# A change to a kernel

A Trainium2 kernel in raw Bass. Each change is traced through the code before it is run; then its result is given, and at the end why.

## The inputs

The reference program's inputs, by name, type and shape:

~~~text
x: float32 [32, 56, 256]
ctx_2048: float32 [32, 1500, 256]
g_xattn: float32 [1]
g_ffn: float32 [1]
L0_xattn_Wq: float32 [256, 256]
L0_xattn_Wk: float32 [256, 256]
L0_xattn_Wv: float32 [256, 256]
L0_ffn_W_gate: float32 [16, 256]
L0_ffn_W_qkv: float32 [768, 256]
~~~

## The kernel

This version passes the check below. Parts that the changes do not touch are left out, as marked.

~~~python
from contextlib import ExitStack
import concourse.bass as bass
from concourse import mybir
F32 = mybir.dt.float32
F32R = mybir.dt.float32r
F16 = mybir.dt.float16
BF16 = mybir.dt.bfloat16
ALU = mybir.AluOpType
ACT = mybir.ActivationFunctionType
AX = mybir.AxisListType
P = 128
B, N, D = 32, 56, 256
M = 1500
H, DH = 32, 8
FH, FD = 16, 16
TILES = 12
MT = M // TILES
PAIRS = B // 2
HALF = 64
IC = D // P
G = 8
TRI = (H + 2) // 3
VW = DH + 1
PAIR_TILES = 2 * TILES
AHEAD_P, AHEAD_T = 3, 5
VB = 6
LN_EPS, RMS_EPS = 1e-5, 1e-6
MASKED = -3.0e38
def gated_attention_kernel(nc, x, ctx_in, g_xattn, g_ffn, wq, wk, wv, w_gate, w_qkv, out):
    with ExitStack() as stack:
        def sb(name, shape, dt=F32):
            return stack.enter_context(nc.sbuf_tensor(name, shape, dt))
        def psum(name, shape):
            return stack.enter_context(nc.psum_tensor(name, shape, F32))
        def sem(name):
            return stack.enter_context(nc.semaphore(name))
        S = psum("S", [P, 4, 512])
        PV = psum("PV", [P, 512])
        Y = psum("Y", [P, 512])
        XC = psum("XC", [P, 512])
        XK = psum("XK", [P, 512])
# ... lines 42 to 63 left out
        CH = 4
# ... lines 65 to 93 left out
        kn3 = sb("kn3", [P, H])
        kr = sb("kr", [P, 2, H])
        kc = sb("kc", [P, 2, H, DH])
        khat = sb("khat", [P, H, DH])
        kp = sb("kp", [P, 2, G, 2, 32], F16)
        kt = sb("kt", [P, G, P], F16)
        q_bd = sb("q_bd", [P, 2, G, 4, N], F16)
        prob = sb("prob", [P, 2, H * N])
        pvs = sb("pvs", [P, 504])
        rden = sb("rden", [P, H])
        rdg = sb("rdg", [P, H])
        att = sb("att", [P, H, DH])
        xn2 = sb("xn2", [P, D])
        xt2 = sb("xt2", [P, IC, P])
        qt2 = sb("qt2", [P, 2, P])
        gmax = sb("gmax", [P, 1])
        gdif = sb("gdif", [P, FH])
        gexp = sb("gexp", [P, FH])
        gsum = sb("gsum", [P, 1])
# ... lines 113 to 137 left out
        q_tr, q_te, q_mm, q_cp, q_sqd, q_msd, q_lnd, q_r0, q_hat, q_hi, q_lo, q_t4, q_done = map(sem, (
            "q_tr", "q_te", "q_mm", "q_cp", "q_sqd", "q_msd", "q_lnd", "q_r0", "q_hat", "q_hi", "q_lo", "q_t4",
            "q_done"))
        ctx_loaded = [sem("ctx_loaded0"), sem("ctx_loaded1")]
        t1_done, cth_ready, ctl_ready, proj_done, sq_done, ms_done, me_done, kln_done, r0_done = map(sem, (
            "t1_done", "cth_ready", "ctl_ready", "proj_done", "sq_done", "ms_done", "me_done", "kln_done",
            "r0_done"))
        newton, khat_done, hi_done, lo_done, t2_done, kt_ready = map(sem, (
            "newton", "khat_done", "hi_done", "lo_done", "t2_done", "kt_ready"))
        y_free = sem("y_free")
        sca_done, scb_done, expa_done, expb_done, qbd_ready = map(sem, (
            "sca_done", "scb_done", "expa_done", "expb_done", "qbd_ready"))
        pv_done, pvs_ready, sel_done, pv_free, den_done, rdg_done, x1_done = map(sem, (
            "pv_done", "pvs_ready", "sel_done", "pv_free", "den_done", "rdg_done", "x1_done"))
        f_xn, f_t1, f_xt, f_proj, f_gate, f_qt = map(sem, (
            "f_xn", "f_t1", "f_xt", "f_proj", "f_gate", "f_qt"))
        f_gdif, f_gexp, f_kv, f_rep, f_t2, f_kst, f_ksb, f_vsb, f_att, f_smax, f_sdif, f_exp = map(sem, (
            "f_gdif", "f_gexp", "f_kv", "f_rep", "f_t2", "f_kst", "f_ksb", "f_vsb", "f_att", "f_smax", "f_sdif",
            "f_exp"))
        f_t3, f_pt, f_y, f_ry, f_out, f_stored = map(sem, ("f_t3", "f_pt", "f_y", "f_ry", "f_out", "f_stored"))
        def ffn_store(sp):
            with sp.Fori(0, PAIRS) as t:
                sp.wait_ge(f_out, t + 1)
                for j in range(2):
                    sp.dma_start(out[bass.ds(t * 2 + j, 1)].rearrange("o n d -> (o n) d"),
                                 xs[HALF * j:HALF * j + N, bass.ds(t, 1)].rearrange("p o d -> p (o d)")
                                 ).then_inc(f_stored, 16)
            sp.wait_ge(f_stored, 16 * B)
        def ffn_gpsimd(pool):
            with pool.Fori(0, PAIRS) as t:
                pool.wait_ge(f_kst, t + 1)
                nc.gpsimd.tensor_tensor(
                    ks_bd[:], ks_t[:].rearrange("p (j o k) -> p j o k", j=2, o=1)[:, :, :, 0:N]
                    .broadcast_to((P, 2, 8, N)),
                    mask8[:].rearrange("p (j h o) -> p j h o", j=1, o=1).broadcast_to((P, 2, 8, N)), ALU.mult
                ).then_inc(f_ksb, 1)
        def norm_estimate(act, which):
            act.wait_ge(ln_ve, which + 1)
            nc.scalar.activation(vln[:, which], ve[:, which], ACT.Ln).then_inc(ln_ln, 1)
            act.wait_ge(ln_ln, which + 1)
            nc.scalar.activation(rst[:, which], vln[:, which], ACT.Exp, scale=-0.5).then_inc(ln_r0, 1)
        def newton_step(dve, y, arg, tmp, base):
            nc.vector.tensor_tensor(tmp, y, y, ALU.mult).then_inc(nw, 1)
            dve.wait_ge(nw, base + 1)
            nc.vector.scalar_tensor_tensor(tmp, tmp, -0.5, arg, ALU.mult, ALU.mult).then_inc(nw, 1)
            dve.wait_ge(nw, base + 2)
            nc.vector.scalar_tensor_tensor(y, tmp, 1.5, y, ALU.add, ALU.mult).then_inc(nw, 1)
            dve.wait_ge(nw, base + 3)
        def layer_norm(dve, which, nw_base):
            for t in range(PAIRS):
                nc.vector.bn_stats(stats[:, which, t], xs[:, t]).then_inc(ln_stat, 1)
            for t in range(PAIRS):
                dve.wait_ge(ln_stat, which * PAIRS + t + 1)
                nc.vector.bn_aggr(mv[:, which, t], stats[:, which, t]).then_inc(ln_agg, 1)
            dve.wait_ge(ln_agg, (which + 1) * PAIRS)
            nc.vector.tensor_scalar(ve[:, which], mv[:, which, :, 1], LN_EPS, None, ALU.add).then_inc(ln_ve, 1)
            dve.wait_ge(ln_r0, which + 1)
            newton_step(dve, rst[:, which], ve[:, which], nt[:, 0:PAIRS], nw_base)
        def normed(dst, which, t):
            tile = bass.ds(t, 1)
            return nc.vector.tensor_scalar(
                dst, xs[:, tile].rearrange("p o d -> p (o d)"), mv[:, which, tile, 0], rst[:, which, tile],
                ALU.subtract, ALU.mult)
        def ffn_scalar(act):
            norm_estimate(act, 1)
            with act.Fori(0, PAIRS) as t:
                act.wait_ge(f_t1, t + 1)
                nc.scalar.copy(xt2[:], x_ctx).then_inc(f_xt, 1)
                act.wait_ge(f_proj, t + 1)
                nc.scalar.copy(qt2[:], XK[:, 0:256].rearrange("p (c m) -> p c m", c=2)).then_inc(f_qt, 1)
                act.wait_ge(f_gdif, t + 1)
                nc.scalar.activation(gexp[:], gdif[:], ACT.Exp).then_inc(f_gexp, 1)
                act.wait_ge(f_t2, t + 1)
                nc.scalar.copy(ks_t[:], XC[:, 256:384]).then_inc(f_kst, 1)
                act.wait_ge(f_sdif, t + 1)
                nc.scalar.activation(pr[:, :, 0:N], sdif[:], ACT.Exp, scale=FD ** -0.5).then_inc(f_exp, 1)
                act.wait_ge(f_t3, t + 1)
                nc.scalar.copy(pt[:].rearrange("p (a h) q -> p a (h q)", a=2), S[:, 2:4]).then_inc(f_pt, 1)
        def ffn_vector(dve):
            dve.wait_ge(x1_done, B)
            layer_norm(dve, 1, 3 + 3 * CH)
            with dve.Fori(0, PAIRS) as t:
                row = xs[:, bass.ds(t, 1)].rearrange("p o d -> p (o d)")
                normed(xn2[:], 1, t).then_inc(f_xn, 1)
                logits = XK[:, 256:256 + FH]
                dve.wait_ge(f_proj, t + 1)
                dve.wait_ge(f_qt, t + 1)
                nc.vector.tensor_reduce(gmax[:], logits, AX.X, ALU.max).then_inc(f_gate, 1)
                dve.wait_ge(f_gate, t * 8 + 1)
                nc.vector.tensor_scalar(gdif[:], logits, gmax[:], None, ALU.subtract).then_inc(f_gdif, 1)
                nc.vector.scalar_tensor_tensor(gkey[:], logits, gmax[:], first[:], ALU.is_equal, ALU.mult
                                               ).then_inc(f_gate, 1)
                dve.wait_ge(f_gate, t * 8 + 2)
                nc.vector.tensor_reduce(gkmax[:], gkey[:], AX.X, ALU.max).then_inc(f_gate, 1)
                dve.wait_ge(f_gate, t * 8 + 3)
                nc.vector.tensor_scalar(pick[:], gkey[:], gkmax[:], None, ALU.is_equal).then_inc(f_gate, 1)
                dve.wait_ge(f_gate, t * 8 + 4)
                nc.vector.tensor_tensor(kvm[:], Y[:].rearrange("p (e h d) -> p e h d", e=2, h=FH),
                                        pick[:].rearrange("p (e h o) -> p e h o", e=1, o=1)
                                        .broadcast_to((P, 2, FH, FD)), ALU.mult).then_inc(f_gate, 1)
                dve.wait_ge(f_gate, t * 8 + 5)
                nc.vector.tensor_reduce(kvs[:], kvm[:].rearrange("p e h d -> p e d h"), AX.X, ALU.add
                                        ).then_inc(f_kv, 1)
                dve.wait_ge(f_kv, t + 1)
                nc.vector.tensor_copy(ks_rep[:], kvs[:, 0:1].broadcast_to((P, 8, FD))).then_inc(f_rep, 1)
                dve.wait_ge(f_gexp, t + 1)
                nc.vector.tensor_reduce(gsum[:], gexp[:], AX.X, ALU.add).then_inc(f_gate, 1)
                dve.wait_ge(f_gate, t * 8 + 6)
                nc.vector.reciprocal(top1[:], gsum[:]).then_inc(f_gate, 1)
                dve.wait_ge(f_gate, t * 8 + 7)
                nc.vector.tensor_scalar(vsh[:], kvs[:, 1], top1[:], None, ALU.mult).then_inc(f_gate, 1)
                dve.wait_ge(f_gate, t * 8 + 8)
                for j in range(2):
                    for h in range(2):
                        tail = nc.vector.tensor_copy(vs_bd[HALF * h:HALF * h + HALF, j, h, 0:FD],
                                                     vsh[HALF * j:HALF * j + HALF])
                tail.then_inc(f_vsb, 1)
                scores = S[:, 0:2, 0:8 * N].rearrange("p c (h k) -> p c h k", h=8)
                dve.wait_ge(f_att, t + 1)
                nc.vector.tensor_reduce(smax[:].rearrange("p (c h) -> p c h", c=2), scores, AX.X, ALU.max
                                        ).then_inc(f_smax, 1)
                dve.wait_ge(f_smax, t + 1)
                nc.vector.tensor_tensor(sdif[:].rearrange("p (c h) k -> p c h k", c=2), scores,
                                        smax[:].rearrange("p (c h o) -> p c h o", c=2, o=1)
                                        .broadcast_to((P, 2, 8, N)), ALU.subtract).then_inc(f_sdif, 1)
                got = PV[:, 0:FH * (FD + 1)].rearrange("p (h c) -> p h c", c=FD + 1)
                dve.wait_ge(f_y, t + 1)
                nc.vector.reciprocal(ry[:], got[:, :, FD]).then_inc(f_ry, 1)
                dve.wait_ge(f_ry, t * 3 + 1)
                nc.vector.tensor_scalar(ry[:], ry[:], tg[:, 1:2], None, ALU.mult).then_inc(f_ry, 1)
                dve.wait_ge(f_ry, t * 3 + 2)
                nc.vector.tensor_tensor(yo[:], got[:, :, 0:FD], ry[:].rearrange("p (h o) -> p h o", o=1)
                                        .broadcast_to((P, FH, FD)), ALU.mult).then_inc(f_ry, 1)
                dve.wait_ge(f_ry, t * 3 + 3)
                nc.vector.tensor_tensor(row, row, yo[:].rearrange("p h d -> p (h d)"), ALU.add).then_inc(f_out, 1)
        def ffn_tensor(pe):
            pe.wait_ge(kt_ready, B * TILES + 1)
            pe.wait_ge(x1_done, B)
            with pe.Fori(0, PAIRS) as t:
                pe.wait_ge(f_xn, t + 1)
                for c in range(IC):
                    tail = nc.tensor.transpose(x_ctx[:, c], xn2[:, c * P:c * P + P], ident[:])
                tail.then_inc(f_t1, 1)
                pe.wait_ge(f_xt, t + 1)
                for c in range(IC):
                    nc.tensor.matmul(XK[:, 256:256 + FH], xt2[:, c], wg_t[:, c], start=(c == 0),
                                     stop=(c == IC - 1))
                for o in range(2):
                    for c in range(IC):
                        nc.tensor.matmul(XK[:, o * P:o * P + P], wqkv_t[:, c, o * P:o * P + P], xt2[:, c],
                                         start=(c == 0), stop=(c == IC - 1))
                for c in range(IC):
                    tail = nc.tensor.matmul(Y[:], xt2[:, c], wqkv_t[:, c, D:3 * D], start=(c == 0),
                                            stop=(c == IC - 1))
                tail.then_inc(f_proj, 1)
                pe.wait_ge(f_rep, t + 1)
                nc.tensor.transpose(XC[:, 256:384], ks_rep[:].rearrange("p h d -> p (h d)"), ident[:]
                                    ).then_inc(f_t2, 1)
                pe.wait_ge(f_qt, t + 1)
                pe.wait_ge(f_ksb, t + 1)
                for c in range(2):
                    for j in range(2):
                        dst = S[HALF * j:HALF * j + HALF, c, 0:8 * N]
                        nc.tensor.matmul(dst, qt2[:, c, HALF * j:HALF * j + HALF],
                                         ks_bd[:, j].rearrange("p h k -> p (h k)"), start=True, stop=False)
                        tail = nc.tensor.matmul(dst, causal[:], spread[:].rearrange("p h k -> p (h k)"),
                                                start=False, stop=True)
                tail.then_inc(f_att, 1)
                pe.wait_ge(f_exp, t + 1)
                for h in range(8):
                    tail = nc.tensor.transpose(S[:, 2 + h // 4, (h % 4) * P:(h % 4 + 1) * P],
                                               pr[:, 2 * h:2 * h + 2].rearrange("p a k -> p (a k)"), ident[:])
                tail.then_inc(f_t3, 1)
                pe.wait_ge(f_pt, t + 1)
                pe.wait_ge(f_vsb, t + 1)
                for h in range(8):
                    for j in range(2):
                        tail = nc.tensor.matmul(
                            PV[HALF * j:HALF * j + HALF, h * 2 * (FD + 1):(h + 1) * 2 * (FD + 1)],
                            pt[:, h, HALF * j:HALF * j + HALF], vs_bd[:, j].rearrange("p h d -> p (h d)"),
                            start=True, stop=True)
                tail.then_inc(f_y, 1)
        block = stack.enter_context(nc.Block())
        N_LOADS = 9
        @block.sync
        def _(sp):
            sp.wait_ge(s_mem, 1)
            for j in range(2):
                sp.dma_start(xs[HALF * j:HALF * j + N], x.rearrange("(p j) n d -> j n p d", j=2)[j]).then_inc(s_ld, 16)
            sp.dma_start(wn_q[:], wq.rearrange("(r p) i -> p r i", p=P)).then_inc(s_ld, 16)
            sp.dma_start(wn_kv[:, 0], wk.rearrange("(r p) i -> p r i", p=P)).then_inc(s_ld, 16)
            sp.dma_start(wn_kv[:, 1], wv.rearrange("(r p) i -> p r i", p=P)).then_inc(s_ld, 16)
            sp.dma_start(wn_qkv[:], w_qkv.rearrange("(r p) i -> p r i", p=P)).then_inc(s_ld, 16)
            sp.dma_start(wn_g[:], w_gate).then_inc(s_ld, 16)
            sp.dma_start(gates[:, 0:1], g_xattn.rearrange("(o a) -> o a", o=1).broadcast_to((P, 1))).then_inc(s_ld, 16)
            sp.dma_start(gates[:, 1:2], g_ffn.rearrange("(o a) -> o a", o=1).broadcast_to((P, 1))).then_inc(s_ld, 16)
            rows = ctx_in.rearrange("b (p t) d -> b p t d", t=TILES)
            for b in range(2):
                sp.dma_start(cx[0:MT, b], rows[b]).then_inc(ctx_loaded[b], 16)
            with sp.Fori(0, PAIRS - 1) as pair:
                for b in range(2):
                    sp.wait_ge(t1_done, pair * PAIR_TILES + TILES * (b + 1))
                    sp.dma_start(cx[0:MT, b], rows[bass.ds(pair * 2 + (2 + b), 1)].rearrange("o p t d -> (o p) t d")
                                 ).then_inc(ctx_loaded[b], 16)
            sp.wait_ge(t1_done, B * TILES - TILES)
            sp.dma_start(cx[0:MT, 0], rows[0]).then_inc(ctx_loaded[0], 16)
            ffn_store(sp)
        @block.gpsimd
        def _(pool):
            nc.gpsimd.memset(c_eps[:], RMS_EPS)
            nc.gpsimd.memset(c_half[:], -0.5)
            nc.gpsimd.memset(c_three[:], 1.5)
            nc.gpsimd.memset(ident[:], 0.0).then_inc(s_id, 1)
            pool.wait_ge(s_id, 1)
            nc.gpsimd.affine_select(out=ident[:], in_=ident[:], compare_op=ALU.not_equal, fill=1.0, base=0,
                                    pattern=[[-1, P]], channel_multiplier=1).then_inc(s_id, 1)
            nc.gpsimd.memset(causal[:], 0.0).then_inc(s_id, 1)
            pool.wait_ge(s_id, 3)
            nc.gpsimd.affine_select(out=causal[:], in_=causal[:], compare_op=ALU.is_ge, fill=MASKED, base=0,
                                    pattern=[[1, HALF]], channel_multiplier=-1).then_inc(s_id, 1)
            def build_q(par, pair):
                src = q_t[:, :, bass.ds(pair, 1), HALF * par:HALF * par + N]
                nc.gpsimd.tensor_tensor(
                    q_bd[:, par], src.rearrange("p g o n -> p g o n").broadcast_to((P, G, 4, N)),
                    mask_q[:].rearrange("p (o h) n -> p o h n", o=1).broadcast_to((P, G, 4, N)),
                    ALU.mult).then_inc(qbd_ready, 1)
            def keys_rsqrt(T, k):
                pool.wait_ge(ms_done, T + 1)
                nc.gpsimd.tensor_tensor(kme[:, k % 2], kms[:, k % 2], c_eps[:], ALU.add).then_inc(me_done, 1)
                pool.wait_ge(me_done, T + 1)
                pool.wait_ge(r0_done, T + 1)
                nc.gpsimd.tensor_tensor(kmh[:], kme[:, k % 2], c_half[:], ALU.mult)
                nc.gpsimd.tensor_tensor(kn1[:], kr0[:, k % 2], kr0[:, k % 2], ALU.mult).then_inc(newton, 1)
                pool.wait_ge(newton, T * 4 + 1)
                nc.gpsimd.tensor_tensor(kn2[:], kn1[:], kmh[:], ALU.mult).then_inc(newton, 1)
                pool.wait_ge(newton, T * 4 + 2)
                nc.gpsimd.tensor_tensor(kn3[:], kn2[:], c_three[:], ALU.add).then_inc(newton, 1)
                pool.wait_ge(newton, T * 4 + 3)
                nc.gpsimd.tensor_tensor(kr[:, k % 2], kn3[:], kr0[:, k % 2], ALU.mult).then_inc(newton, 1)
            pool.wait_ge(s_const, 1)
            pool.wait_ge(q_done, CH)
            build_q(0, 0)
            for k in range(AHEAD_P):
                keys_rsqrt(k, k)
            with pool.Fori(0, PAIRS) as pair:
                T0 = pool.snap(pair * PAIR_TILES)
                for par in range(2):
                    for i in range(TILES):
                        t = par * TILES + i
                        keys_rsqrt(T0 + (t + 3), t + 3)
                        if i == 2:
                            build_q(1 - par, pair + par)
            ffn_gpsimd(pool)
        @block.scalar
        def _(act):
            act.wait_ge(s_ld, 16 * N_LOADS)
            nc.scalar.activation(tg[:], gates[:], ACT.Tanh).then_inc(s_tanh, 1)
            nc.scalar.preload_act_table_set("natural_log_exp_and_others")
            act.wait_ge(s_wt, 1)
            nc.scalar.copy(wq_t[:].rearrange("p c (r o) -> p c r o", r=2),
                           S[:, 2].rearrange("p (c r o) -> p c r o", c=IC, r=2)).then_inc(s_wc, 1)
            for n, bank in enumerate((S[:, 3], Y, XK)):
                nc.scalar.copy(wqkv_t[:, :, n * 256:n * 256 + 256].rearrange("p c (r o) -> p c r o", r=2),
                               bank[:].rearrange("p (c r o) -> p c r o", c=IC, r=2)).then_inc(s_wc, 1)
            nc.scalar.copy(wg_t[:], XC[:, 0:IC * FH].rearrange("p (c o) -> p c o", c=IC)).then_inc(s_wc, 1)
            norm_estimate(act, 0)
            with act.Fori(0, CH) as c:
                act.wait_ge(q_tr, c + 1)
                nc.scalar.copy(xn_t[:].rearrange("p (a u) c m -> p a (u c m)", a=2), S[:, 0:2]).then_inc(q_te, 1)
                act.wait_ge(q_mm, c + 1)
                nc.scalar.activation(q_sq[:].rearrange("p (a h) d -> p a (h d)", a=2), S[:, 2:4], ACT.Square,
                                     scale=DH ** -0.5).then_inc(q_sqd, 1)
                nc.scalar.copy(q_sb[:].rearrange("p (a h) d -> p a (h d)", a=2), S[:, 2:4]).then_inc(q_cp, 1)
                act.wait_ge(q_msd, c + 1)
                nc.scalar.activation(q_ln[:], q_ms[:], ACT.Ln).then_inc(q_lnd, 1)
                act.wait_ge(q_lnd, c + 1)
                nc.scalar.activation(q_r[:], q_ln[:], ACT.Exp, scale=-0.5).then_inc(q_r0, 1)
            def drain_projection(T, k):
                act.wait_ge(proj_done, T + 1)
                nc.scalar.copy(v9[:, k % VB, 0:H * VW].rearrange("p (h c) -> p h c", c=VW)[:, :, 0:DH],
                               Y[:, 256:512].rearrange("p (h d) -> p h d", d=DH))
                y_keys = Y[:, 0:256].rearrange("p (h d) -> p h d", d=DH)
                nc.scalar.activation(ksq[:, k % 2], y_keys, ACT.Square, scale=DH ** -0.5).then_inc(sq_done, 1)
                if k >= 2:
                    act.wait_ge(khat_done, T - 1)
                nc.scalar.copy(kc[:, k % 2], y_keys).then_inc(y_free, 1)
            def context_hi(T, k):
                act.wait_ge(t1_done, T + 1)
                nc.scalar.copy(cth[:, k % 2], x_ctx).then_inc(cth_ready, 1)
            def keys_estimate(T, k):
                act.wait_ge(me_done, T + 1)
                nc.scalar.activation(kln[:, k % 2], kme[:, k % 2], ACT.Ln).then_inc(kln_done, 1)
                act.wait_ge(kln_done, T + 1)
                nc.scalar.activation(kr0[:, k % 2], kln[:, k % 2], ACT.Exp, scale=-0.5).then_inc(r0_done, 1)
            def exps(T, k, half, scores, done):
                act.wait_ge(scores, T + 1)
                dst = prob[0:MT, k % 2, half * 896:half * 896 + 896].rearrange("p (a n) -> p a n", a=2)
                nc.scalar.activation(dst, S[0:MT, 2 * half:2 * half + 2, 0:448], ACT.Exp,
                                     scale=DH ** -0.5).then_inc(done, 1)
            act.wait_ge(q_cp, CH)
            nc.scalar.copy(kln[:, 0], q_ln[:, 0:H]).then_inc(expa_done, 1)
            nc.scalar.copy(kln[:, 1], q_ln[:, 0:H]).then_inc(expb_done, 1)
            context_hi(0, 0)
            for k in range(AHEAD_P):
                context_hi(k + 1, k + 1)
                drain_projection(k, k)
                keys_estimate(k, k)
            context_hi(4, 4)
            with act.Fori(0, PAIRS) as pair:
                T0 = act.snap(pair * PAIR_TILES)
                for par in range(2):
                    for i in range(TILES):
                        t = par * TILES + i
                        T = T0 + t
                        if i < TILES - 1:
                            drain_projection(T + 3, t + 3)
                            exps(T, t, 0, sca_done, expa_done)
                            context_hi(T + 5, t + 5)
                            keys_estimate(T + 3, t + 3)
                            exps(T, t, 1, scb_done, expb_done)
                        else:
                            exps(T, t, 0, sca_done, expa_done)
                            exps(T, t, 1, scb_done, expb_done)
                            act.wait_ge(pv_done, pair * 2 + (par + 1))
                            nc.scalar.copy(pvs[:], PV[:, 0:504]).then_inc(pvs_ready, 1)
                            drain_projection(T + 3, t + 3)
                            context_hi(T + 5, t + 5)
                            keys_estimate(T + 3, t + 3)
            ffn_scalar(act)
        @block.vector
        def _(dve):
            nc.vector.memset(xs[:], 0.0)
            nc.vector.memset(cx[96:P], 0.0).then_inc(s_mem, 1)
            nc.vector.memset(v9[:], 1.0)
            nc.vector.memset(q_t[:, :, PAIRS], 0.0)
            nc.vector.memset(pr[:], 0.0)
            nc.vector.memset(vs_bd[:], 0.0).then_inc(s_vz, 1)
# ... lines 475 to 507 left out
            with dve.Fori(0, CH) as c:
# ... lines 509 to 512 left out
                dve.wait_ge(q_hat, c * 3 + 1)
                nc.vector.tensor_scalar(q_ms[:], q_ms[:], RMS_EPS, None, ALU.add).then_inc(q_msd, 1)
                dve.wait_ge(q_r0, c + 1)
                newton_step(dve, q_r[:], q_ms[:], nt[:], c * 3 + 3)
                dve.wait_ge(q_cp, c + 1)
                nc.vector.tensor_tensor(q_sb[:], q_sb[:], q_r[:].rearrange("p (h o) -> p h o", o=1)
                                        .broadcast_to((P, CH * H, DH)), ALU.mult).then_inc(q_hat, 1)
                dve.wait_ge(q_hat, c * 3 + 2)
                hat = q_sb[:].rearrange("p (g o h) d -> p g o (h d)", o=1, h=4).broadcast_to((P, CH * G, 2, 32))
# ... lines 522 to 529 left out
                tail.then_inc(q_done, 1)
            def context_lo(T, k):
                dve.wait_ge(cth_ready, T + 1)
                nc.vector.tensor_tensor(ctl[:, k % 2], x_ctx, cth[:, k % 2].bitcast(F32), ALU.subtract
                                        ).then_inc(ctl_ready, 1)
            def keys_ms(T, k):
                dve.wait_ge(sq_done, T + 1)
                nc.vector.tensor_reduce(kms[:, k % 2], ksq[:, k % 2], AX.X, ALU.add).then_inc(ms_done, 1)
            def keys_norm(T, k):
                dve.wait_ge(newton, T * 4 + 4)
                nc.vector.tensor_tensor(khat[:], kc[:, k % 2],
                                        kr[:, k % 2].rearrange("p (h o) -> p h o", o=1).broadcast_to((P, H, DH)),
                                        ALU.mult).then_inc(khat_done, 1)
            hat = khat[:].rearrange("p (g h) d -> p g (h d)", h=4)
            def keys_hi(T, k):
                dve.wait_ge(khat_done, T + 1)
                nc.vector.tensor_copy(kp[:, k % 2, :, 0], hat).then_inc(hi_done, 1)
            def keys_lo(T, k):
                dve.wait_ge(hi_done, T + 1)
                nc.vector.tensor_tensor(kp[:, k % 2, :, 1], hat, kp[:, k % 2, :, 0], ALU.subtract
                                        ).then_inc(lo_done, 1)
            def keys_spread(T, k):
                dve.wait_ge(t2_done, T + 1)
                for odd in range(2):
                    for dst in range(2):
                        tail = nc.vector.tensor_copy(
                            kt[HALF * dst:HALF * dst + HALF].rearrange("p (c o) m -> p c o m", o=2)[:, :, odd],
                            x_key[HALF * odd:HALF * odd + HALF])
                tail.then_inc(kt_ready, 1)
            def normalise(par, pair):
                rows = slice(HALF * par, HALF * par + N)
                got = PV[rows, 0:H * VW].rearrange("p (h c) -> p h c", c=VW)
                n = pair * 2 + (par + 1)
                dve.wait_ge(sel_done, n)
                nc.vector.reciprocal(rden[rows], got[:, :, DH]).then_inc(den_done, 1)
                dve.wait_ge(den_done, n)
                nc.vector.tensor_scalar(rdg[rows], rden[rows], tg[rows, 0:1], None, ALU.mult).then_inc(rdg_done, 1)
                dve.wait_ge(rdg_done, n)
                nc.vector.tensor_tensor(att[rows], got[:, :, 0:DH], rdg[rows].rearrange("p (h o) -> p h o", o=1)
                                        .broadcast_to((N, H, DH)), ALU.mult).then_inc(pv_free, 1)
                dve.wait_ge(pv_free, n + 1)
                row = xs[rows, bass.ds(pair, 1)].rearrange("p o d -> p (o d)")
                nc.vector.tensor_tensor(row, row, att[rows].rearrange("p h d -> p (h d)"), ALU.add
                                        ).then_inc(x1_done, 1)
            dve.wait_ge(q_done, CH)
            nc.vector.memset(PV[:], 1.0).then_inc(pv_free, 1)
            dve.wait_ge(s_tanh, 1)
            context_lo(0, 0)
            context_lo(1, 1)
            for k in range(AHEAD_P):
                keys_ms(k, k)
                context_lo(k + 2, k + 2)
                if k < 2:
                    keys_norm(k, k)
                    keys_hi(k, k)
                    keys_lo(k, k)
            keys_spread(0, 0)
            with dve.Fori(0, PAIRS) as pair:
                T0 = dve.snap(pair * PAIR_TILES)
                for par in range(2):
                    for i in range(TILES):
                        t = par * TILES + i
                        T = T0 + t
                        last = i == TILES - 1
                        if not last:
                            keys_ms(T + 3, t + 3)
                        keys_spread(T + 1, t + 1)
                        keys_norm(T + 2, t + 2)
                        if not last:
                            context_lo(T + 5, t + 5)
                        keys_hi(T + 2, t + 2)
                        keys_lo(T + 2, t + 2)
                        if last:
                            keys_ms(T + 3, t + 3)
                            context_lo(T + 5, t + 5)
                            normalise(par, pair)
            ffn_vector(dve)
        @block.tensor
        def _(pe):
            pe.wait_ge(s_id, 4)
            pe.wait_ge(s_ld, 16 * N_LOADS)
            for w in range(2):
                for c in range(IC):
                    for r in range(2):
                        nc.tensor.transpose(S[:, w, (c * 2 + r) * P:(c * 2 + r + 1) * P],
# ... lines 615 to 628 left out
            with pe.Fori(0, CH) as c:
# ... lines 630 to 644 left out
                        tail = nc.tensor.transpose(bank[:].bitcast(F16)[:, g * P:g * P + P],
                                                   q4[:, u, g].rearrange("p a r -> p (a r)"), ident16[:])
                tail.then_inc(q_t4, 1)
                pe.wait_ge(q_done, c + 1)
            def context_transpose(T, k):
                tile = k % TILES
                for c in range(IC):
                    tail = nc.tensor.transpose(x_ctx[:, c], cx[:, (k // TILES) % 2, tile, c * P:c * P + P], ident[:])
                tail.then_inc(t1_done, 1)
            def project(k, part):
                steps = [(a, w, c) for a, w in ((cth, w_hi), (cth, w_lo), (ctl, w_hi)) for c in range(IC)]
                for n, (a, w, c) in list(enumerate(steps))[3 * part:3 * part + 3]:
                    tail = nc.tensor.matmul(Y[:], a[:, k % 2, c], w[:, c].rearrange("p e h d -> p (e h d)"),
                                            start=(n == 0), stop=(n == len(steps) - 1))
                if part:
                    tail.then_inc(proj_done, 1)
            def key_transpose(T, k):
                for c in range(4):
                    tail = nc.tensor.transpose(x_key[:, c], kp[:, k % 2, 2 * c:2 * c + 2].rearrange(
                        "p g a r -> p (g a r)"), ident16[:])
                tail.then_inc(t2_done, 1)
            def score(par, half, done):
                for g in range(4 * half, 4 * half + 4):
                    tail = nc.tensor.matmul(S[:, g // 2, (g % 2) * 4 * N:(g % 2 + 1) * 4 * N], kt[:, g],
                                            q_bd[:, par, g].rearrange("p h n -> p (h n)"), start=True, stop=True)
                tail.then_inc(done, 1)
            def weigh(k, done=None):
                tile = k % TILES
                for j in range(TRI):
                    quad, slot = j % 4, j // 4
                    n = min(3 * N, H * N - 3 * N * j)
                    tail = nc.tensor.matmul(PV[32 * quad:32 * quad + 32, slot * 3 * N:slot * 3 * N + n],
                                            v9[0:MT, k % VB, j * 3 * VW:j * 3 * VW + 32],
                                            prob[0:MT, k % 2, j * 3 * N:j * 3 * N + n],
                                            start=(tile == 0 and slot == 0), stop=(tile == TILES - 1),
                                            skip_group_check=True)
                if done is not None:
                    tail.then_inc(done, 1)
            def select(par):
                for slot in range(3):
                    for a in range(3):
                        dst = PV[HALF * par:HALF * par + N, 0:36 * VW].rearrange("p (s i a c) -> p s a i c", s=3, i=4,
                                                                                a=3)[:, slot, a]
                        tail = nc.tensor.matmul(
                            dst, pvs[:, slot * 3 * N + a * N:slot * 3 * N + a * N + N],
                            ident[:].rearrange("p (i r) -> p i r", r=32)[:, :, a * VW:a * VW + VW],
                            start=True, stop=True)
                tail.then_inc(sel_done, 1)
            pe.wait_ge(ctx_loaded[0], 16)
            context_transpose(0, 0)
            for k in range(AHEAD_P):
                pe.wait_ge(ctl_ready, k + 1)
                context_transpose(k + 1, k + 1)
                if k > 0:
                    pe.wait_ge(y_free, k)
                project(k, 0)
                project(k, 1)
            pe.wait_ge(ctl_ready, 4)
            context_transpose(4, 4)
            pe.wait_ge(lo_done, 1)
            key_transpose(0, 0)
            with pe.Fori(0, PAIRS) as pair:
                T0 = pe.snap(pair * PAIR_TILES)
                for par in range(2):
                    for i in range(TILES):
                        t = par * TILES + i
                        T = T0 + t
                        last = i == TILES - 1
                        if not last:
                            pe.wait_ge(y_free, T + 3)
                            project(t + 3, 0)
                            project(t + 3, 1)
                        if i == 0:
                            pe.wait_ge(qbd_ready, pair * 2 + (par + 1))
                        pe.wait_ge(kt_ready, T + 1)
                        pe.wait_ge(expa_done, T + 1)
                        score(par, 0, sca_done)
                        pe.wait_ge(expb_done, T + 1)
                        score(par, 1, scb_done)
                        if i == TILES - AHEAD_T:
                            pe.wait_ge(ctx_loaded[1 - par], (pair + (1 + par)) * 16)
                        if not last:
                            pe.wait_ge(ctl_ready, T + 5)
                            context_transpose(T + 5, t + 5)
                        pe.wait_ge(lo_done, T + 2)
                        key_transpose(T + 1, t + 1)
                        if i == 1:
                            pe.wait_ge(pv_free, pair * 2 + (par + 1))
                        if i > 0:
                            weigh(t - 1)
                        if last:
                            pe.wait_ge(y_free, T + 3)
                            project(t + 3, 0)
                            pe.wait_ge(expa_done, T + 2)
                            pe.wait_ge(expb_done, T + 2)
                            weigh(t, pv_done)
                            project(t + 3, 1)
                            pe.wait_ge(ctl_ready, T + 5)
                            context_transpose(T + 5, t + 5)
                            pe.wait_ge(pvs_ready, pair * 2 + (par + 1))
                            select(par)
            ffn_tensor(pe)
_INS = ["x", "ctx_2048", "g_xattn", "g_ffn", "L0_xattn_Wq", "L0_xattn_Wk", "L0_xattn_Wv", "L0_ffn_W_gate",
        "L0_ffn_W_qkv"]
def kernel(**inputs):
    import numpy as _np
    import concourse.bacc as _bacc
    from concourse import mybir as _mybir
    from concourse.bass_utils import run_bass_kernel_spmd as _run
    nc = _bacc.Bacc("TRN2", target_bir_lowering=False, num_devices=1)
    arrays, args = {}, []
    for name in _INS:
        a = _np.ascontiguousarray(inputs[name])
        arrays[f"in_{name}_dram"] = a
        args.append(nc.dram_tensor(f"in_{name}_dram", a.shape, _mybir.dt.from_np(a.dtype), kind="ExternalInput").ap())
    args.append(nc.dram_tensor("out_0_dram", (B, N, D), _mybir.dt.float32, kind="ExternalOutput").ap())
# ... lines 761 to 764 left out
~~~

## The check

Each version is built for the chip and then run in the instruction-level simulator with its race detector on. The run must end, and the outputs must be finite and agree with the reference within bounds. A version can fail by a data race, a semaphore race, a deadlock, NaN or inf, wrong values, a read of memory that it has not written, or a refusal by the build. The simulator fills memory that was never written with NaN and refuses most reads of bytes that still belong to an earlier tile. The race detector takes semaphore waits and drains, with what follows from them, as order. Queue order serves between TensorE's matmuls and transposes, except in the row-tile case below; on another engine it does not order a compute instruction's write after an earlier compute instruction's read, whatever the distance. It also counts as data races, when nothing orders them, two engines on one PSUM bank and 32-partition quadrant, reads included; two matmuls from different row tiles of one tiling mode into one bank and quadrant; and two Pool instructions in which different Q7 cores both read or both write the same 16 partitions, the cores being counted from each operand's start partition. A wait on an engine's compute instruction covers its earlier compute instructions. Most reads of SBUF or PSUM bytes last written under another tensor's name are refused, padding included.

## Change 1, to the kernel above

~~~diff
--- before.py
+++ after.py
@@ -100,6 +100,7 @@
         q_bd = sb("q_bd", [P, 2, G, 4, N], F16)
         prob = sb("prob", [P, 2, H * N])
         pvs = sb("pvs", [P, 504])
+        got = sb("got", [P, H * VW])
         rden = sb("rden", [P, H])
         rdg = sb("rdg", [P, H])
         att = sb("att", [P, H, DH])
@@ -149,6 +150,7 @@
             "sca_done", "scb_done", "expa_done", "expb_done", "qbd_ready"))
         pv_done, pvs_ready, sel_done, pv_free, den_done, rdg_done, x1_done = map(sem, (
             "pv_done", "pvs_ready", "sel_done", "pv_free", "den_done", "rdg_done", "x1_done"))
+        att_done = sem("att_done")
         f_xn, f_t1, f_xt, f_proj, f_gate, f_qt = map(sem, (
             "f_xn", "f_t1", "f_xt", "f_proj", "f_gate", "f_qt"))
         f_gdif, f_gexp, f_kv, f_rep, f_t2, f_kst, f_ksb, f_vsb, f_att, f_smax, f_sdif, f_exp = map(sem, (
@@ -377,16 +379,15 @@
             pool.wait_ge(s_const, 1)
             pool.wait_ge(q_done, CH)
             build_q(0, 0)
-            for k in range(AHEAD_P):
+            for k in range(AHEAD_P + 1):
                 keys_rsqrt(k, k)
             with pool.Fori(0, PAIRS) as pair:
                 T0 = pool.snap(pair * PAIR_TILES)
-                for par in range(2):
-                    for i in range(TILES):
-                        t = par * TILES + i
-                        keys_rsqrt(T0 + (t + 3), t + 3)
-                        if i == 2:
-                            build_q(1 - par, pair + par)
+                for k in range(1, PAIR_TILES + 1):
+                    keys_rsqrt(T0 + (k + AHEAD_P), k + AHEAD_P)
+                    if k % TILES == 2:
+                        par = k // TILES
+                        build_q(1 - par, pair + par)
             ffn_gpsimd(pool)
         @block.scalar
         def _(act):
@@ -443,26 +444,24 @@
                 drain_projection(k, k)
                 keys_estimate(k, k)
             context_hi(4, 4)
+            def act_step(T, k, pair):
+                drain_projection(T + 3, k + 3)
+                if k and k % TILES == 0:
+                    act.wait_ge(pv_done, pair * 2 + k // TILES)
+                    nc.scalar.copy(pvs[:], PV[:, 0:504]).then_inc(pvs_ready, 1)
+                exps(T, k, 0, sca_done, expa_done)
+                context_hi(T + 5, k + 5)
+                exps(T, k, 1, scb_done, expb_done)
+                keys_estimate(T + 3, k + 3)
+                if k and k % TILES == 0:
+                    rows = slice(HALF * (k // TILES - 1), HALF * (k // TILES - 1) + N)
+                    act.wait_ge(sel_done, pair * 2 + k // TILES)
+                    nc.scalar.copy(got[rows], PV[rows, 0:H * VW]).then_inc(pv_free, 1)
+            act_step(0, 0, 0)
             with act.Fori(0, PAIRS) as pair:
                 T0 = act.snap(pair * PAIR_TILES)
-                for par in range(2):
-                    for i in range(TILES):
-                        t = par * TILES + i
-                        T = T0 + t
-                        if i < TILES - 1:
-                            drain_projection(T + 3, t + 3)
-                            exps(T, t, 0, sca_done, expa_done)
-                            context_hi(T + 5, t + 5)
-                            keys_estimate(T + 3, t + 3)
-                            exps(T, t, 1, scb_done, expb_done)
-                        else:
-                            exps(T, t, 0, sca_done, expa_done)
-                            exps(T, t, 1, scb_done, expb_done)
-                            act.wait_ge(pv_done, pair * 2 + (par + 1))
-                            nc.scalar.copy(pvs[:], PV[:, 0:504]).then_inc(pvs_ready, 1)
-                            drain_projection(T + 3, t + 3)
-                            context_hi(T + 5, t + 5)
-                            keys_estimate(T + 3, t + 3)
+                for k in range(1, PAIR_TILES + 1):
+                    act_step(T0 + k, k, pair)
             ffn_scalar(act)
         @block.vector
         def _(dve):
@@ -558,19 +557,28 @@
                 tail.then_inc(kt_ready, 1)
             def normalise(par, pair):
                 rows = slice(HALF * par, HALF * par + N)
-                got = PV[rows, 0:H * VW].rearrange("p (h c) -> p h c", c=VW)
+                sums = got[rows].rearrange("p (h c) -> p h c", c=VW)
                 n = pair * 2 + (par + 1)
-                dve.wait_ge(sel_done, n)
-                nc.vector.reciprocal(rden[rows], got[:, :, DH]).then_inc(den_done, 1)
+                dve.wait_ge(pv_free, n + 1)
+                nc.vector.reciprocal(rden[rows], sums[:, :, DH]).then_inc(den_done, 1)
                 dve.wait_ge(den_done, n)
                 nc.vector.tensor_scalar(rdg[rows], rden[rows], tg[rows, 0:1], None, ALU.mult).then_inc(rdg_done, 1)
                 dve.wait_ge(rdg_done, n)
-                nc.vector.tensor_tensor(att[rows], got[:, :, 0:DH], rdg[rows].rearrange("p (h o) -> p h o", o=1)
-                                        .broadcast_to((N, H, DH)), ALU.mult).then_inc(pv_free, 1)
-                dve.wait_ge(pv_free, n + 1)
+                nc.vector.tensor_tensor(att[rows], sums[:, :, 0:DH], rdg[rows].rearrange("p (h o) -> p h o", o=1)
+                                        .broadcast_to((N, H, DH)), ALU.mult).then_inc(att_done, 1)
+                dve.wait_ge(att_done, n)
                 row = xs[rows, bass.ds(pair, 1)].rearrange("p o d -> p (o d)")
                 nc.vector.tensor_tensor(row, row, att[rows].rearrange("p h d -> p (h d)"), ALU.add
                                         ).then_inc(x1_done, 1)
+            def dve_step(T, k, pair):
+                keys_ms(T + 3, k + 3)
+                keys_spread(T + 1, k + 1)
+                keys_norm(T + 2, k + 2)
+                context_lo(T + 5, k + 5)
+                keys_hi(T + 2, k + 2)
+                keys_lo(T + 2, k + 2)
+                if k and k % TILES == 0:
+                    normalise(k // TILES - 1, pair)
             dve.wait_ge(q_done, CH)
             nc.vector.memset(PV[:], 1.0).then_inc(pv_free, 1)
             dve.wait_ge(s_tanh, 1)
@@ -584,25 +592,11 @@
                     keys_hi(k, k)
                     keys_lo(k, k)
             keys_spread(0, 0)
+            dve_step(0, 0, 0)
             with dve.Fori(0, PAIRS) as pair:
                 T0 = dve.snap(pair * PAIR_TILES)
-                for par in range(2):
-                    for i in range(TILES):
-                        t = par * TILES + i
-                        T = T0 + t
-                        last = i == TILES - 1
-                        if not last:
-                            keys_ms(T + 3, t + 3)
-                        keys_spread(T + 1, t + 1)
-                        keys_norm(T + 2, t + 2)
-                        if not last:
-                            context_lo(T + 5, t + 5)
-                        keys_hi(T + 2, t + 2)
-                        keys_lo(T + 2, t + 2)
-                        if last:
-                            keys_ms(T + 3, t + 3)
-                            context_lo(T + 5, t + 5)
-                            normalise(par, pair)
+                for k in range(1, PAIR_TILES + 1):
+                    dve_step(T0 + k, k, pair)
             ffn_vector(dve)
         @block.tensor
         def _(pe):
@@ -651,13 +645,12 @@
                 for c in range(IC):
                     tail = nc.tensor.transpose(x_ctx[:, c], cx[:, (k // TILES) % 2, tile, c * P:c * P + P], ident[:])
                 tail.then_inc(t1_done, 1)
-            def project(k, part):
+            def project(k):
                 steps = [(a, w, c) for a, w in ((cth, w_hi), (cth, w_lo), (ctl, w_hi)) for c in range(IC)]
-                for n, (a, w, c) in list(enumerate(steps))[3 * part:3 * part + 3]:
+                for n, (a, w, c) in enumerate(steps):
                     tail = nc.tensor.matmul(Y[:], a[:, k % 2, c], w[:, c].rearrange("p e h d -> p (e h d)"),
                                             start=(n == 0), stop=(n == len(steps) - 1))
-                if part:
-                    tail.then_inc(proj_done, 1)
+                tail.then_inc(proj_done, 1)
             def key_transpose(T, k):
                 for c in range(4):
                     tail = nc.tensor.transpose(x_key[:, c], kp[:, k % 2, 2 * c:2 * c + 2].rearrange(
@@ -668,7 +661,7 @@
                     tail = nc.tensor.matmul(S[:, g // 2, (g % 2) * 4 * N:(g % 2 + 1) * 4 * N], kt[:, g],
                                             q_bd[:, par, g].rearrange("p h n -> p (h n)"), start=True, stop=True)
                 tail.then_inc(done, 1)
-            def weigh(k, done=None):
+            def weigh(k):
                 tile = k % TILES
                 for j in range(TRI):
                     quad, slot = j % 4, j // 4
@@ -678,8 +671,8 @@
                                             prob[0:MT, k % 2, j * 3 * N:j * 3 * N + n],
                                             start=(tile == 0 and slot == 0), stop=(tile == TILES - 1),
                                             skip_group_check=True)
-                if done is not None:
-                    tail.then_inc(done, 1)
+                if tile == TILES - 1:
+                    tail.then_inc(pv_done, 1)
             def select(par):
                 for slot in range(3):
                     for a in range(3):
@@ -697,52 +690,43 @@
                 context_transpose(k + 1, k + 1)
                 if k > 0:
                     pe.wait_ge(y_free, k)
-                project(k, 0)
-                project(k, 1)
+                project(k)
             pe.wait_ge(ctl_ready, 4)
             context_transpose(4, 4)
             pe.wait_ge(lo_done, 1)
             key_transpose(0, 0)
+            def pe_step(T, k, pair):
+                par = (k // TILES) % 2
+                ends = k > 0 and k % TILES == 0
+                pe.wait_ge(y_free, T + 3)
+                project(k + 3)
+                if ends:
+                    weigh(k - 1)
+                if k % TILES == 0:
+                    pe.wait_ge(qbd_ready, pair * 2 + (k // TILES + 1))
+                pe.wait_ge(kt_ready, T + 1)
+                pe.wait_ge(expa_done, T + 1)
+                score(par, 0, sca_done)
+                pe.wait_ge(expb_done, T + 1)
+                score(par, 1, scb_done)
+                if (k + AHEAD_T) % TILES == 0:
+                    pe.wait_ge(ctx_loaded[1 - par], (pair + (1 + par)) * 16)
+                pe.wait_ge(ctl_ready, T + 5)
+                context_transpose(T + 5, k + 5)
+                if ends:
+                    pe.wait_ge(pvs_ready, pair * 2 + k // TILES)
+                    select(k // TILES - 1)
+                pe.wait_ge(lo_done, T + 2)
+                key_transpose(T + 1, k + 1)
+                if k % TILES == 1:
+                    pe.wait_ge(pv_free, pair * 2 + (k // TILES + 1))
+                if k > 0 and not ends:
+                    weigh(k - 1)
+            pe_step(0, 0, 0)
             with pe.Fori(0, PAIRS) as pair:
                 T0 = pe.snap(pair * PAIR_TILES)
-                for par in range(2):
-                    for i in range(TILES):
-                        t = par * TILES + i
-                        T = T0 + t
-                        last = i == TILES - 1
-                        if not last:
-                            pe.wait_ge(y_free, T + 3)
-                            project(t + 3, 0)
-                            project(t + 3, 1)
-                        if i == 0:
-                            pe.wait_ge(qbd_ready, pair * 2 + (par + 1))
-                        pe.wait_ge(kt_ready, T + 1)
-                        pe.wait_ge(expa_done, T + 1)
-                        score(par, 0, sca_done)
-                        pe.wait_ge(expb_done, T + 1)
-                        score(par, 1, scb_done)
-                        if i == TILES - AHEAD_T:
-                            pe.wait_ge(ctx_loaded[1 - par], (pair + (1 + par)) * 16)
-                        if not last:
-                            pe.wait_ge(ctl_ready, T + 5)
-                            context_transpose(T + 5, t + 5)
-                        pe.wait_ge(lo_done, T + 2)
-                        key_transpose(T + 1, t + 1)
-                        if i == 1:
-                            pe.wait_ge(pv_free, pair * 2 + (par + 1))
-                        if i > 0:
-                            weigh(t - 1)
-                        if last:
-                            pe.wait_ge(y_free, T + 3)
-                            project(t + 3, 0)
-                            pe.wait_ge(expa_done, T + 2)
-                            pe.wait_ge(expb_done, T + 2)
-                            weigh(t, pv_done)
-                            project(t + 3, 1)
-                            pe.wait_ge(ctl_ready, T + 5)
-                            context_transpose(T + 5, t + 5)
-                            pe.wait_ge(pvs_ready, pair * 2 + (par + 1))
-                            select(par)
+                for k in range(1, PAIR_TILES + 1):
+                    pe_step(T0 + k, k, pair)
             ffn_tensor(pe)
 _INS = ["x", "ctx_2048", "g_xattn", "g_ffn", "L0_xattn_Wq", "L0_xattn_Wk", "L0_xattn_Wv", "L0_ffn_W_gate",
         "L0_ffn_W_qkv"]
~~~

### Trace

**Step 1. The hunks in order.**
- `got = sb("got", [P, H * VW])`: new SBUF tensor, 288 fp32 (1152 bytes) per partition.
- `att_done`: new semaphore, DVE to DVE.
- Pool: prologue `keys_rsqrt` runs 0..3, loop runs k = 1..24, `build_q` at `k % TILES == 2`.
- ScalarE: `act_step`, peeled at 0, then k = 1..24. The `pvs` copy moves into step 12/24, `keys_estimate` goes last, and a new copy PV to `got` increments `pv_free`.
- VectorE: `normalise` reads `got` and waits on `pv_free`; `dve_step` is peeled the same way.
- TensorE: `project` is whole, `weigh` signals `pv_done` itself, `pe_step` is peeled. The removed last-tile block held `pe.wait_ge(expa_done, T + 2)` and `pe.wait_ge(expb_done, T + 2)` before `weigh(t, pv_done)`.

**Step 2. Pool counts.** Steps run 0..3, then T0+4..T0+27; for pair 15 (T0 = 360) the last is 387. `ms_done` must reach 388: `keys_ms` covers 0..2 in the prologue, then T+3 for T = 0..384, so 0..387. The counts match. `build_q` fires at k = 2 (par 0, `build_q(1, pair)`) and k = 14 (par 1, `build_q(0, pair + 1)`). `qbd_ready` gets 1, then 2·pair+2 and 2·pair+3. PE waits for 1 at step 0, for 2·pair+2 at k = 12 and for 2·pair+3 at k = 24, which uses `q_bd[:, 0]`. For pair 15 that is `q_t[:, :, PAIRS]`, zeroed by `nc.vector.memset(q_t[:, :, PAIRS], 0.0)`.

Could `build_q(1, pair)` overwrite `q_bd` while old scores read it? It follows `keys_rsqrt(T0+5)`, whose chain `ms_done`, `sq_done`, `proj_done` reaches `project(T0+5)` in PE step T0+2, after the scores of T0-1. At k = 14 the chain reaches PE step T0+14, after score T0+11. Both are ordered.

**Step 3. Rings.** k advances 24 per pair: 24 % 2 = 0 and 24 % 6 = 0, so `k % 2` and `k % VB` agree with T. `cx` for k+5 = 29 gives slot 0, tile 5, inside the reloaded batch. The `ctx_loaded` waits fall at k = 7 and 19, before transposes 12 and 24; the last is `ctx_loaded[0]` at 17·16, and there are 1+15+1 = 17 loads.

**Step 4. `cth` and `ctl`.** Step T: does `context_hi(T+5)` overwrite `cth[(T+3)%2]` too early? It waits for `t1_done` T+6, whose transpose follows `project(T+3)` on PE, and that transpose waited for `ctl_ready` T+5, which covers the DVE reads. `project(T+3)` itself needs `ctl_ready` T+4, waited for in PE step T-1, or before the peeled step for T = 0.

**Step 5. The moved key work.** `ksq` for T+3 is written before the `khat_done` wait, while DVE `keys_ms(T+1)` reads that slot. `keys_estimate(T+2)` in the prior ScalarE step waited for `me_done` T+3, which implies `ms_done` T+3. `kms` slot T+3 is rewritten after `keys_norm(T+1)` waited for `newton`, past Pool's read. `kr` for T+4 follows `ms_done` T+5, issued after `keys_norm(T+2)`. None of these opens.

**Step 6. `got`, `pv_free`, `att_done`.** `got` is written only on rows 0:56 or 64:120 and read on the same rows after `dve.wait_ge(pv_free, n + 1)`. ScalarE may read PSUM and write SBUF. `pv_free`: DVE's memset gives 1; ScalarE gives 2·pair+2 at k = 12 and 2·pair+3 at k = 24. PE waits for 2·pair+1 at k = 1 and 2·pair+2 at k = 13. The first ScalarE increment follows `sel_done`, hence PE's earlier wait for 1, so the two sources are ordered. Rewriting the same `got` rows 24 steps later follows the `khat_done` waits, which cover that `normalise`. `att_done` reaches n = 1..32, and each wait follows its increment. `att` reuse is covered through the `pv_free` wait, since ScalarE and PE waited on later DVE increments.

**Step 7. `weigh` at the end of a batch.** `weigh(k - 1)` reads `prob[0:MT, (k-1) % 2]`, written by the two `exps(T-1)`. The prologue increments each exp semaphore once, so `exps(T-1)` brings `expa_done` and `expb_done` to T+1.

In an ordinary step, say T = 5, PE waits for `expa_done` 6 and `expb_done` 6 for the scores, and only then reaches `if k > 0 and not ends: weigh(k - 1)`. Ordered.

For T = 12, `ends` is true and PE runs:
- `pe.wait_ge(y_free, T + 3)`, value 15;
- `project(15)`;
- `weigh(11)`, reading `prob[:, 1]`;
- only afterwards `pe.wait_ge(expa_done, T + 1)`, value 13, and later `expb_done` 13.

Does `y_free` 15 imply the exps of tile 11? The fifteenth increment comes from `drain_projection(14)`, the first call in `act_step(11)`. Both `exps(11, ...)` come after it on ScalarE. A wait covers earlier instructions, not later ones.

**Step 8. Another path to `exps(11)`?** PE's waits in step 11:
- `kt_ready` 12: `keys_spread(11)`, DVE step 10.
- `expa_done` 12 and `expb_done` 12: `exps(10)` only.
- `ctl_ready` 16: `context_lo(15)`, DVE step 10, needing `context_hi(15)` in ScalarE step 10.
- `lo_done` 13: `keys_lo(12)`, DVE step 10, needing the `newton` of tile 12, whose estimate is `keys_estimate(12)` in ScalarE step 9.

None reaches the exps of step 11. `exps(11, half 1)` even waits for `scb_done` from PE's step 11, while PE needs no answer before `weigh(11)`. The removed `expa_done, T + 2` and `expb_done, T + 2` waits carried exactly this order, and nothing printed replaces them. The write of `prob[:, 1]` for tile 11 and the matmul read are unordered.

**Step 9. Remaining places.** The `pvs` copy waits for `pv_done` of 2·pair + k//12, one increment per batch. `select` waits for `pvs_ready`, and the next weigh waits for `pv_free`. No wait cycle forms: at step 12 ScalarE needs only `project(15)` and `weigh(11)` before its `pvs` copy, and PE reaches both first. In the tail, `x1_done` 32 comes after `keys_spread(385)` and `context_lo(389)` on DVE, and `f_xt` covers ScalarE's last Y reads before PE rewrites Y. Buffers in lines 113 to 137 are left out and are not judged.

**Step 10. Weighing.** The first eleven weighs are ordered; the twelfth reads `prob` unsynchronised, and so does every batch's last tile. Stale probabilities could also make finite wrong values, but the missing order exists on every schedule, first at T = 12 of pair 0, long before outputs are compared. A data race on `prob` between ScalarE's exp writes and TensorE's `weigh` is the expected first failure.

Verdict before the run: it fails with a data race (chance of passing: 4 in 100).

### Result

The version failed with a data race.

~~~text
RaceCondition: Single-core race (core 0)
READ(prob) without proper synchronization with prior op WRITE(prob) which is Activation instruction #142, but this READ is only synchronized with Activation instructions through #141.
Prior Instruction I-1047 : ACT Activation wait:S[sca_done]>=R[Activation_tmp_963] out=[dt.float32@prob_set+1792:[[3584, 125], [1, 896]]] in=[dt.float32@S_set:[[2048, 125], [512, 2], [1, 448]], 0, 0.3535533905932738, 0] func=ActivationFunctionType.Exp  update:S[expa_done]++1
Current Instruction I-2960 :  PE Matmult out=[dt.float32@PV_set:[[512, 32], [1, 168]]] in=[dt.float32@prob_set+1792:[[3584, 125], [1, 168]], dt.float32@v9_set+1525:[[1830, 125], [1, 32]]] start_tensor_calc=False stop_tensor_calc=True tile_size=(128, 32) tile_position=(0, 0) 
~~~

## Trying a fix

Steps 7 and 8 found this fault. The refused read is `weigh(11)` in `pe_step` 12: `prob_set+1792` is the second `prob` slot, and I-1047 is the half-0 `exps(11)`, Activation #142, against coverage only through #141. The repair has to restore both exp waits before that `weigh`.

~~~diff
--- before.py
+++ after.py
@@ -702,4 +702,6 @@
                 project(k + 3)
                 if ends:
+                    pe.wait_ge(expa_done, T + 1)
+                    pe.wait_ge(expb_done, T + 1)
                     weigh(k - 1)
                 if k % TILES == 0:
~~~

At T = 12 both waits ask for 13, which the prologue increment and `exps(0)` to `exps(11)` supply, so both halves of the slot are written before the matmul. No cycle is expected: `exps(11)` needs scores and a context transpose that PE issued in step 11. The `pv_free`, `got` and key buffer orders recount cleanly. The remaining risk is a second fault hidden by the early stop, in the FFN tail or left-out lines. Chance of passing: 88 in 100.

The patched version passed the check.

The run confirms the order for the last tile of each batch, in the simulator only; it was not run on a chip. The patch cures the fault. One phrase is too strong: "has to restore both exp waits". The `expb_done` wait alone covers the earlier half-0 exp on ScalarE, so the `expa_done` wait adds no order. At these steps `score(par, 0, sca_done)` can no longer run beside the previous tile's half-1 exp.

## Why change 1 failed

The deciding rule, also in the Trainium skill's architecture overview, is that engines run independently and only semaphores order them. A wait on an engine's compute instruction covers that engine's earlier compute instructions, as the check states, and none of its later ones. Before the change `pe.wait_ge(expa_done, T + 2)` and `pe.wait_ge(expb_done, T + 2)` protected the read in `weigh(t, pv_done)`. A chip could read tile 9's old probabilities: harm, not run.

The trace in hindsight. The forecast before the first run was right. Steps 7 and 8 decided it. Step 9 has one false statement: "at step 12 ScalarE needs only `project(15)` and `weigh(11)` before its `pvs` copy". It also waits for `khat_done` 14 through `act.wait_ge(khat_done, T - 1)`, met by `keys_norm(13)` in DVE step 11, so no cycle follows. The passing run of the patched version settles in the simulator the doubts closed in steps 2 to 6, and the absence of a deadlock. Step 9 left lines 113 to 137 unjudged.

To carry over. When software-pipelined steps are re-cut so that a consumer moves ahead of its step's waits, list the waits removed with the old block and check that a wait still ahead of the consumer needs an increment made by the producer's write itself or by something ordered after it, directly or through other engines. An increment made before the write on the same engine does not cover it.
